# A change to a kernel

A Trainium2 kernel in raw Bass. Each change is traced through the code before it is run; then its result is given, and at the end why.

## The inputs

The reference program's inputs, by name, type and shape:

~~~text
L0_attn_x: float32 [1, 2048, 128]
L0_attn_Wq: float32 [128, 128]
L0_attn_Wk: float32 [128, 128]
L0_attn_Wv: float32 [128, 128]
L0_attn_Wo: float32 [128, 128]
L0_attn_Wf1: float32 [128, 8]
L0_attn_Wf2: float32 [8, 128]
L0_attn_Wg1: float32 [128, 8]
L0_attn_Wg2: float32 [8, 128]
L0_attn_norm_weight: float32 [128]
L0_ffn_gate_w: float32 [8, 128]
L0_ffn_we_gate: float32 [8, 128, 344]
L0_ffn_we_up: float32 [8, 128, 344]
L0_ffn_we_down: float32 [8, 344, 128]
L0_ffn_sw_gate: float32 [128, 344]
L0_ffn_sw_up: float32 [128, 344]
L0_ffn_sw_down: float32 [344, 128]
~~~

## The kernel

This version passes the check below. Parts that the changes do not touch are left out, as marked.

~~~python
from contextlib import ExitStack
import concourse.bass as bass
from concourse import mybir
P = 128
F32 = mybir.dt.float32
F32R = mybir.dt.float32r
I32 = mybir.dt.int32
ALU = mybir.AluOpType
ACT = mybir.ActivationFunctionType
AX_X = mybir.AxisListType.X
CHUNK = 512
TILES = CHUNK // P
EPS = 1e-5
RSQRT_MAGIC = 0x5F3759DF
NEWTON_STEPS = 3
def build(nc, x, Wq, Wk, Wv, Wo, Wf1, Wf2, Wg1, Wg2, norm_weight, gate_w,
          we_gate, we_up, we_down, sw_gate, sw_up, sw_down, out):
    _, TOKENS, E = x.shape
    D = Wf1.shape[1]
    HEADS = E // D
    NE, _, FD = we_gate.shape
    NX = NE + 1
    CHUNKS = TOKENS // CHUNK
    SCALE = float(D) ** -0.5
    ROWS = [(j, min(P, FD - j)) for j in range(0, FD, P)]
    NJ = len(ROWS)
# ... lines 27 to 32 stand in the diff
            return ctx.enter_context(nc.sbuf_tensor(name, shape, dt))
        def bank(name):
            return ctx.enter_context(nc.psum_tensor(name, [P, CHUNK], F32))
        def sem(name):
            return ctx.enter_context(nc.semaphore(name))
        w_out = sb("w_out", [P, E])
# ... lines 39 to 41 left out
        norm_w = sb("norm_w", [P, 1])
# ... lines 43 to 46 left out
        vrep_hi = sb("vrep_hi", [P, D, E], F32R)
        vrep_lo = sb("vrep_lo", [P, D, E], F32R)
# ... lines 49 to 52 left out
        down_hi = sb("down_hi", [P, NX, NJ, E], F32R)
        down_lo = sb("down_lo", [P, NX, NJ, E], F32R)
        ident = sb("ident", [P, P])
        head_of = sb("head_of", [P, HEADS])
# ... lines 57 to 71 stand in the diff
        k = sb("k", [P, CHUNK])
        f = sb("f", [P, CHUNK])
        g = sb("g", [P, CHUNK])
        state = sb("state", [P, 2, CHUNK])
# ... lines 76 to 78 left out
        qs_lo = sb("qs_lo", [P, 2, CHUNK], F32R)
        og = sb("og", [P, CHUNK])
        rs_rows = sb("rs_rows", [HEADS, CHUNK])
# ... lines 82 to 92 stand in the diff
        ff = sb("ff", [P, 2 * CHUNK])
        ff_hi = sb("ff_hi", [P, 2 * CHUNK], F32R)
        ff_lo = sb("ff_lo", [P, 2 * CHUNK], F32R)
        xs = sb("xs", [P, 2, CHUNK])
        xs_hi = sb("xs_hi", [P, 2, CHUNK], F32R)
        xs_lo = sb("xs_lo", [P, 2, CHUNK], F32R)
        sg = sb("sg", [P, 2, CHUNK])
        h = sb("h", [P, 2, CHUNK])
        h_hi = sb("h_hi", [P, 3, CHUNK], F32R)
        h_lo = sb("h_lo", [P, 3, CHUNK], F32R)
# ... lines 103 to 109 stand in the diff
        up_ps = [bank("up_ps0"), bank("up_ps1")]
        y_ps = bank("y_ps")
        w_ps = bank("w_ps")
        a_ps = bank("a_ps")
        o_ps = bank("o_ps")
        a_tok = a_ps[:].rearrange("p (i e) -> p i e", e=E)
        w_tok = w_ps[:].rearrange("p (i e) -> p i e", e=E)
        x_in_landed = [sem(f"x_in_landed{c}") for c in range(CHUNKS)]
        attn_w_landed = sem("attn_w_landed")
        small_w_landed = sem("small_w_landed")
        expert_landed = [sem(f"expert_landed{e}") for e in range(NX)]
        out_stored = sem("out_stored")
        pool_const = sem("pool_const")
# ... lines 123 to 129 stand in the diff
        attn_w_hi = sem("attn_w_hi")
        attn_w_ready = sem("attn_w_ready")
# ... lines 132 to 134 left out
        xn_made = sem("xn_made")
# ... lines 136 to 142 left out
        og_made = sem("og_made")
        sq_made = sem("sq_made")
        sq_summed = sem("sq_summed")
        rs_made = sem("rs_made")
        rs_turned = sem("rs_turned")
        rs_copied = sem("rs_copied")
        rs_spread = sem("rs_spread")
        on_made = sem("on_made")
        attn_projected = sem("attn_projected")
        attn_read = sem("attn_read")
        x2n_made = sem("x2n_made")
        x2_turned = sem("x2_turned")
        x2_copied = sem("x2_copied")
        x2_lo_made = sem("x2_lo_made")
        logits_made = sem("logits_made")
        z_made = sem("z_made")
        exp_made = sem("exp_made")
        cw_made = sem("cw_made")
        cw_turned = sem("cw_turned")
        cw_hi_made = sem("cw_hi_made")
        cw_lo_made = sem("cw_lo_made")
        v_spread = sem("v_spread")
        kv_made = sem("kv_made")
        scanned = sem("scanned")
# ... lines 167 to 170 left out
        qs_summed = sem("qs_summed")
        cw_spread = sem("cw_spread")
        xs_made = sem("xs_made")
        xs_hi_made = sem("xs_hi_made")
        xs_lo_made = sem("xs_lo_made")
        gate_done = sem("gate_done")
        up_done = sem("up_done")
        silu_done = sem("silu_done")
        h_made = sem("h_made")
        h_hi_made = sem("h_hi_made")
        h_lo_made = sem("h_lo_made")
        down_done = sem("down_done")
        y_copied = sem("y_copied")
# ... lines 184 to 190 stand in the diff
                eng.wait_ge(s, value)
        def cols(c):
            return bass.ds(c * CHUNK, CHUNK)
        def ff_cols(c):
            return bass.ds((c % 2) * CHUNK, CHUNK)
        def tile_of(buf, c, i):
            return buf[:, bass.ds(c * TILES + i, 1), :].squeeze(1)
        def tiles(c):
            return bass.ds(c * TILES, TILES)
        def three(out_ap, w_hi, w_lo, v_hi, v_lo, start=True, stop=True):
# ... lines 201 to 206 stand in the diff
            def load_expert(n):
                landed = expert_landed[n]
                gate, up, down = ((sw_gate, sw_up, sw_down) if n == 0
                                  else (we_gate[n - 1], we_up[n - 1], we_down[n - 1]))
                s = n % STAGE
                if n >= STAGE:
                    sp.wait_ge(expert_lo, n - STAGE + 1)
# ... lines 214 to 223 left out
            for i, w in enumerate((Wq, Wk, Wv)):
                sp.dma_start(raw_qkv[:, i, :], w).then_inc(attn_w_landed, 16)
            load_expert(0)
            for c in range(1, CHUNKS):
                sp.dma_start(x_res[:, c * TILES:(c + 1) * TILES, :],
                             x_tok[:, c * TILES:(c + 1) * TILES, :]).then_inc(x_in_landed[c], 16)
            for n in range(1, NX):
                load_expert(n)
# ... lines 232 to 238 stand in the diff
            nc.gpsimd.memset(ident[:], 0.0)
            nc.gpsimd.memset(head_of[:], 1.0)
            nc.gpsimd.memset(head_rows[:], 1.0)
# ... lines 242 to 257 left out
            nc.gpsimd.affine_select(out=pick_expert_f, in_=pick_expert_f, compare_op=ALU.not_equal,
                                    fill=1.0, base=-LO, pattern=[[-1, NE], [0, P]],
# ... lines 260 to 269 stand in the diff
                    pool.nop(nofuse=True)
                    nc.gpsimd.tensor_copy(carry[:, v:v + 1], state[:, v % 2, CHUNK - 1:CHUNK]).then_inc(carried, 1)
# ... lines 272 to 299 stand in the diff
            act.dma_start(raw_fg1[:, 1, :], Wg1).then_inc(small_w_landed, 16)
# ... lines 301 to 303 left out
            act.dma_start(norm_w[:], norm_weight.rearrange("(p a) -> p a", a=1)).then_inc(small_w_landed, 16)
# ... lines 305 to 311 stand in the diff
                    copy(xn_hi[:], a_ps[:]).then_inc(xn_hi_made, 1)
                if s == 2:
                    act.wait_ge(qk_projected, c + 1)
                    atleast(act, qs_made, D * c)
                    nc.scalar.activation(q[:], a_ps[:], ACT.Silu)
                    nc.scalar.activation(k[:], o_ps[:], ACT.Silu).then_inc(qk_made, 1)
                if s == 3:
                    act.wait_ge(fg_projected, c + 1)
                    atleast(act, og_made, c)
                    nc.scalar.activation(f[:], a_ps[:], ACT.Sigmoid)
                    nc.scalar.activation(g[:], o_ps[:], ACT.Sigmoid).then_inc(fg_made, 1)
                if 5 <= s < 5 + D:
                    v = s - 5
# ... lines 325 to 345 stand in the diff
                if s == 25:
# ... lines 347 to 410 stand in the diff
                    link(chain, c, nc.vector.tensor_tensor(t, t, mh, ALU.mult))
                    last = nc.vector.scalar_tensor_tensor(y, t, 1.5, y, ALU.add, ALU.mult)
# ... lines 413 to 444 stand in the diff
                                            ALU.subtract).then_inc(xn_lo_made, 1)
                if 4 <= s < 4 + D:
                    v = s - 4
                    if v == 0:
# ... lines 449 to 459 stand in the diff
                    nc.vector.tensor_tensor(qs[:, v % 2, :], state[:, v % 2, :], q[:], ALU.mult).then_inc(qs_made, 1)
                if s == 13:
# ... lines 462 to 526 stand in the diff
                atleast(dve, h_lo_made, STEPS * c + max(n - 1, 0))
                nc.vector.tensor_tensor(h[0:r, n % 2, :], sg[0:r, n % 2, :], up_ps[n % 2][0:r, :],
                                        ALU.mult).then_inc(h_made, 1)
# ... lines 530 to 549 stand in the diff
            vl = vrep_lo[:].rearrange("p v (h k) -> p v h k", k=D)
# ... lines 551 to 563 left out
            nc.vector.tensor_tensor(proj_lo[:, 2:4, :], fg, proj_hi[:, 2:4, :].bitcast(F32),
                                    ALU.subtract).then_inc(attn_w_ready, 1)
            nc.vector.memset(pick_v[:].bitcast(F32), 0.0).then_inc(pick_copied, 1)
            dve.wait_ge(pick_copied, 1)
            dve.wait_ge(consts_made, 1)
# ... lines 569 to 598 stand in the diff
                if s == 2:
                    pe.wait_ge(xn_lo_made, c + 1)
# ... lines 601 to 607 stand in the diff
                        pe.wait_ge(attn_w_ready, 2)
                    pe.wait_ge(qk_made, c + 1)
                    three(a_ps[:], proj_hi[:, 2, :], proj_lo[:, 2, :], xn_hi[:], xn_lo[:])
                    three(o_ps[:], proj_hi[:, 3, :], proj_lo[:, 3, :], xn_hi[:], xn_lo[:]).then_inc(fg_projected, 1)
                if 4 <= s < 4 + D:
# ... lines 613 to 667 stand in the diff
                e, j = divmod(n, NJ)
                pe.wait_ge(h_lo_made, STEPS * c + n + 1)
                if n == 0:
# ... lines 671 to 677 stand in the diff
                x_hi, x_lo = ff_hi[:, half], ff_lo[:, half]
# ... lines 679 to 692 stand in the diff
                      x_hi, x_lo).then_inc(gate_done, 1)
                if e >= 1:
                    pe.wait_ge(xs_lo_made, NE * c + e)
                    u_hi, u_lo = xs_hi[:, (e - 1) % 2, :], xs_lo[:, (e - 1) % 2, :]
                else:
                    u_hi, u_lo = x_hi, x_lo
                atleast(pe, h_made, STEPS * c + max(n - 1, 0))
                three(up_ps[n % 2][0:r, :], gu_hi[:, e, 1, row:row + r], gu_lo[:, e, 1, row:row + r],
# ... lines 701 to 714 stand in the diff
                turn(a_ps[0:D, i * E:(i + 1) * E], raw_fg1[:, i, :])
            turn(a_ps[:, 2 * E:2 * E + NE], raw_route[:], NE).then_inc(small_turned, 1)
            pe.wait_ge(small_copied, 1)
            for i in range(2):
# ... lines 719 to 734 stand in the diff
    import numpy as np
# ... lines 736 to 748 left out
~~~

## The check

Each version is built for the chip and then run in the instruction-level simulator with its race detector on. The run must end, and the outputs must be finite and agree with the reference within bounds. A version can fail by a data race, a semaphore race, a deadlock, NaN or inf, wrong values, a read of memory that it has not written, or a refusal by the build. The simulator fills memory that was never written with NaN and refuses most reads of bytes that still belong to an earlier tile.

## Change 1, to the kernel above

~~~diff
--- before.py
+++ after.py
@@ -27,6 +27,14 @@
     STEPS = NX * NJ
     LO = 32
     STAGE = 2
+    HEAD = 5
+    EARLY_AT = {0: [0, 1], 1: [2], 2: [3], 4: [4], 7: [5], 8: [6], 10: [7], 12: [8], 13: [9], 16: [10],
+                18: [11], 19: [12], 20: [13]}
+    LATE_AT = {1: [14], 2: [15], 3: [16], 5: [17], 6: [18], 8: [19], 9: [20], 11: [21], 12: [22], 15: [23],
+               17: [24], 19: [25]}
+    END_AT = {STEPS - HEAD + 1: [0], STEPS - HEAD + 2: [1], STEPS - HEAD + 3: [2], STEPS - HEAD + 4: [3]}
+    EARLY, LATE = range(0, 14), range(14, 26)
+    LATE_STEP = {stage: slot + HEAD for slot, stages in LATE_AT.items() for stage in stages}
     assert E == P and TOKENS % CHUNK == 0 and STEPS % 3 == 0 and NE % 2 == 0
     with ExitStack() as ctx:
         def sb(name, shape, dt=F32):
@@ -57,15 +65,17 @@
         head_rows = sb("head_rows", [HEADS, P])
         pick_v = sb("pick_v", [P, D, E], F32R)
         pick_expert = sb("pick_expert", [LO + NE, NE, P], F32R)
-        order = sb("order", [P, TILES, NE])
         x_res = sb("x_res", [P, TOKENS // P, E])
-        stats = sb("stats", [P, TILES, 6])
+        stats = sb("stats", [P, TOKENS // P, 6])
+        x_mom = sb("x_mom", [P, TOKENS // P, 2])
+        x_rs = sb("x_rs", [P, TOKENS // P])
         moments = sb("moments", [P, TILES, 2])
         var_eps = sb("var_eps", [P, TILES * HEADS])
         minus_half = sb("minus_half", [P, TILES * HEADS])
         rs = sb("rs", [P, TILES * HEADS])
         newton = sb("newton", [P, TILES * HEADS])
         xn = sb("xn", [P, TILES, E])
+        an = sb("an", [P, TILES, E])
         xn_hi = sb("xn_hi", [P, CHUNK], F32R)
         xn_lo = sb("xn_lo", [P, CHUNK], F32R)
         q = sb("q", [P, CHUNK])
@@ -82,11 +92,11 @@
         turns = sb("turns", [P, CHUNK])
         z = sb("z", [P, TILES, NE])
         ez = sb("ez", [P, TILES, NE])
-        prob = sb("prob", [P, TILES, NE])
-        rest = sb("rest", [P, TILES, NE])
+        prob = sb("prob", [P, TILES, 2 * NE])
+        rest = sb("rest", [P, TILES, 2 * NE])
+        best = sb("best", [P, TILES, 8])
+        keys = sb("keys", [P, TILES, 8])
         cand = sb("cand", [P, TILES, NE])
-        first = sb("first", [P, TILES, NE])
-        second = sb("second", [P, TILES, NE])
         cw = sb("cw", [P, TILES, NE])
         top = sb("top", [P, 8, TILES])
         cw_rows = sb("cw_rows", [LO + NE, 2 * CHUNK], F32R)
@@ -103,7 +113,6 @@
         y_t = sb("y_t", [P, CHUNK])
         y_stats = sb("y_stats", [P, TILES, 6])
         y_mom = sb("y_mom", [P, TILES, 2])
-        x_out = sb("x_out", [P, TILES, E])
         raw_qkv = y_t[:, 0:3 * E].rearrange("p (w e) -> p w e", w=3)
         pick_expert_f = xs[0:LO + NE].rearrange("p a b -> p (a b)").rearrange("p (e m) -> p e m", e=NE)
         gate_ps = [bank("gate_ps0"), bank("gate_ps1")]
@@ -123,7 +132,7 @@
         consts_made = sem("consts_made")
         stage_cleared = sem("stage_cleared")
         cw_cleared = sem("cw_cleared")
-        picks_made = sem("picks_made")
+        keys_made = sem("keys_made")
         small_turned = sem("small_turned")
         small_copied = sem("small_copied")
         fg_composed = sem("fg_composed")
@@ -184,7 +193,8 @@
         y_turned = sem("y_turned")
         y_read = sem("y_read")
         x_out_made = sem("x_out_made")
-        attn_chain = sem("attn_chain")
+        x_chain = sem("x_chain")
+        late_chain = sem("late_chain")
         y_chain = sem("y_chain")
         def atleast(eng, s, value):
             if not (isinstance(value, int) and value <= 0):
@@ -201,6 +211,48 @@
             nc.tensor.matmul(out_ap, w_hi, v_hi, start=start, stop=False)
             nc.tensor.matmul(out_ap, w_hi, v_lo, start=False, stop=False)
             return nc.tensor.matmul(out_ap, w_lo, v_hi, start=False, stop=stop)
+        def round_of(c, feed_forward, late, early, end):
+            for slot in range(STEPS):
+                n = slot + HEAD
+                if n < STEPS:
+                    feed_forward(n, c, late is not None)
+                else:
+                    feed_forward(n - STEPS, c + 1, late is not None)
+                for stage in EARLY_AT.get(slot, []) if early else []:
+                    early(stage, c + 2)
+                for stage in LATE_AT.get(slot, []) if late else []:
+                    late(stage, c + 1)
+                for stage in END_AT.get(slot, []):
+                    end(stage, c)
+        def program(eng, feed_forward, late, early, end, expert=None, late_counted=None):
+            split = 0
+            for stage in EARLY:
+                early(stage, 0)
+                if expert and stage in (1, 3, 11, 12):
+                    expert(split)
+                    split += 1
+            for stage in EARLY:
+                if stage + LATE[0] in LATE:
+                    late(stage + LATE[0], 0)
+                early(stage, 1)
+                if expert and stage % 2 == 1 and split < NX:
+                    expert(split)
+                    split += 1
+            if late_counted:
+                late_counted()
+            for n in range(HEAD):
+                feed_forward(n, 0, False)
+            with eng.Fori(0, CHUNKS - 2) as c:
+                round_of(c, feed_forward, late, early, end)
+            round_of(CHUNKS - 2, feed_forward, late, None, end)
+            for n in range(HEAD, STEPS):
+                feed_forward(n, CHUNKS - 1, False)
+            for n in range(2):
+                feed_forward(n, CHUNKS, False)
+            for stage in range(4):
+                end(stage, CHUNKS - 1)
+        def spread_bank(c, v):
+            return gate_ps[0] if isinstance(c, int) and c < 2 and v % 2 else a_ps
         block = ctx.enter_context(nc.Block())
         @block.sync
         def _(sp):
@@ -232,7 +284,7 @@
             out_tok = out[0].rearrange("(i p) e -> p i e", p=P)
             with sp.Fori(0, CHUNKS) as c:
                 sp.wait_ge(x_out_made, c + 1)
-                sp.dma_start(out_tok[:, tiles(c), :], x_out[:]).then_inc(out_stored, 16)
+                sp.dma_start(out_tok[:, tiles(c), :], x_res[:, tiles(c), :]).then_inc(out_stored, 16)
             sp.wait_ge(out_stored, 16 * CHUNKS)
         @block.gpsimd
         def _(pool):
@@ -260,10 +312,9 @@
                                     channel_multiplier=1).then_inc(consts_made, 1)
             nc.gpsimd.memset(raw_down[:], 0.0).then_inc(stage_cleared, 1)
             nc.gpsimd.memset(cw_rows[:].bitcast(F32), 0.0).then_inc(cw_cleared, 1)
-            for e in range(NE):
-                last = nc.gpsimd.memset(order[:, :, e:e + 1], float(NE - e))
-            last.then_inc(picks_made, 1)
-            def attention(s, c):
+            nc.gpsimd.memset(prob[:, :, NE:2 * NE], -1.0)
+            nc.gpsimd.memset(keys[:], -1.0).then_inc(keys_made, 1)
+            def early(s, c):
                 if 5 <= s < 5 + D:
                     v = s - 5
                     pool.wait_ge(scanned, D * c + v + 1)
@@ -272,28 +323,29 @@
                     pool.wait_ge(qs_hi_made, D * c + v + 1)
                     nc.gpsimd.tensor_tensor(qs_lo[:, v % 2, :], qs[:, v % 2, :], qs_hi[:, v % 2, :].bitcast(F32),
                                             ALU.subtract).then_inc(qs_lo_made, 1)
-            def split_low(n, c):
-                pool.wait_ge(h_hi_made, STEPS * c + n + 1)
-                nc.gpsimd.tensor_tensor(h_lo[:, n % 3, :], h[:, n % 2, :], h_hi[:, n % 3, :].bitcast(F32),
-                                        ALU.subtract).then_inc(h_lo_made, 1)
-            def expert_low(n):
+            def late(s, c):
+                pass
+            def end(s, c):
+                pass
+            def feed_forward(n, c, beside):
+                if n >= 1 or not (isinstance(c, int) and c == 0):
+                    before = (n - 1) % STEPS
+                    pool.wait_ge(h_hi_made, STEPS * c + n)
+                    nc.gpsimd.tensor_tensor(h_lo[:, before % 3, :], h[:, before % 2, :],
+                                            h_hi[:, before % 3, :].bitcast(F32),
+                                            ALU.subtract).then_inc(h_lo_made, 1)
+                e, j = divmod(n, NJ)
+                if j == 1 and e < NE and not (isinstance(c, int) and c == CHUNKS):
+                    pool.wait_ge(xs_hi_made, NE * c + e + 1)
+                    nc.gpsimd.tensor_tensor(xs_lo[:, e % 2, :], xs[:, e % 2, :], xs_hi[:, e % 2, :].bitcast(F32),
+                                            ALU.subtract).then_inc(xs_lo_made, 1)
+            def expert(n):
                 pool.wait_ge(expert_hi, n + 1)
                 s = n % STAGE
                 nc.gpsimd.tensor_tensor(gu_lo[:, n], raw_gu[:, s], gu_hi[:, n].bitcast(F32), ALU.subtract)
                 nc.gpsimd.tensor_tensor(down_lo[:, n], raw_down[:, s], down_hi[:, n].bitcast(F32),
                                         ALU.subtract).then_inc(expert_lo, 1)
-            for s in range(STEPS):
-                attention(s, 0)
-                if s % 2 == 0 and s // 2 < NX:
-                    expert_low(s // 2)
-            with pool.Fori(0, CHUNKS - 1) as c:
-                for n in range(STEPS):
-                    if n >= 1:
-                        split_low(n - 1, c)
-                    attention(n, c + 1)
-                split_low(STEPS - 1, c)
-            for n in range(STEPS):
-                split_low(n, CHUNKS - 1)
+            program(pool, feed_forward, late, early, end, expert)
         @block.scalar
         def _(act):
             act.dma_start(raw_fg1[:, 0, :], Wf1).then_inc(small_w_landed, 16)
@@ -305,7 +357,7 @@
             act.dma_start(w_out[:], Wo).then_inc(small_w_landed, 16)
             def copy(dst, src):
                 return nc.scalar.activation(dst, src, ACT.Copy)
-            def attention(s, c):
+            def early(s, c):
                 if s == 1:
                     act.wait_ge(xn_turned, c + 1)
                     atleast(act, v_spread, D * c)
@@ -325,21 +377,21 @@
                     act.wait_ge(qs_made, D * c + v + 1)
                     atleast(act, qs_summed, D * c + v - 1)
                     copy(qs_hi[:, v % 2, :], qs[:, v % 2, :]).then_inc(qs_hi_made, 1)
+            def late(s, c):
                 if s == 14:
                     act.wait_ge(og_made, c + 1)
-                    atleast(act, sq_summed, c)
+                    atleast(act, logits_made, c)
                     nc.scalar.activation(turns[:], og[:], ACT.Square).then_inc(sq_made, 1)
                 if s == 15:
                     act.wait_ge(rs_turned, c + 1)
                     atleast(act, rs_spread, c)
-                    copy(rs_rows[:], a_ps[0:HEADS, :]).then_inc(rs_copied, 1)
+                    copy(rs_rows[:], w_ps[0:HEADS, :]).then_inc(rs_copied, 1)
                 if s == 21:
                     act.wait_ge(x2_turned, c + 1)
-                    atleast(act, down_done, STEPS * (c - 1))
                     half = ff_cols(c)
-                    copy(turns[:], a_ps[:])
-                    copy(ff[:, half], a_ps[:])
-                    copy(ff_hi[:, half], a_ps[:]).then_inc(x2_copied, 1)
+                    copy(turns[:], w_ps[:])
+                    copy(ff[:, half], w_ps[:])
+                    copy(ff_hi[:, half], w_ps[:]).then_inc(x2_copied, 1)
                 if s == 23:
                     act.wait_ge(z_made, c + 1)
                     nc.scalar.activation(ez[:], z[:], ACT.Exp).then_inc(exp_made, 1)
@@ -347,64 +399,55 @@
                     act.wait_ge(cw_turned, c + 1)
                     if isinstance(c, int):
                         act.wait_ge(cw_cleared, 1)
-                    copy(cw_rows[0:NE, ff_cols(c)], a_ps[0:NE, :]).then_inc(cw_hi_made, 1)
-            def high(n, c):
-                act.wait_ge(h_made, STEPS * c + n + 1)
-                atleast(act, down_done, STEPS * c + max(n - 2, 0))
-                copy(h_hi[:, n % 3, :], h[:, n % 2, :]).then_inc(h_hi_made, 1)
-            def feed_forward(n, c):
-                act.wait_ge(gate_done, STEPS * c + n + 1)
-                atleast(act, h_made, STEPS * c + max(n - 1, 0))
-                r = ROWS[n % NJ][1]
-                nc.scalar.activation(sg[0:r, n % 2, :], gate_ps[n % 2][0:r, :], ACT.Silu).then_inc(silu_done, 1)
-                if n >= 1:
-                    high(n - 1, c)
+                    copy(cw_rows[0:NE, ff_cols(c)], w_ps[0:NE, :]).then_inc(cw_hi_made, 1)
+            def feed_forward(n, c, beside):
+                if not (isinstance(c, int) and c == CHUNKS):
+                    act.wait_ge(gate_done, STEPS * c + n + 1)
+                    atleast(act, h_made, STEPS * c + max(n - 1, 0))
+                    r = ROWS[n % NJ][1]
+                    nc.scalar.activation(sg[0:r, n % 2, :], gate_ps[n % 2][0:r, :], ACT.Silu).then_inc(silu_done, 1)
+                elif n == 1:
+                    return
+                if n >= 1 or not (isinstance(c, int) and c == 0):
+                    before = (n - 1) % STEPS
+                    act.wait_ge(h_made, STEPS * c + n)
+                    atleast(act, down_done, STEPS * c + n - 3)
+                    copy(h_hi[:, before % 3, :], h[:, before % 2, :]).then_inc(h_hi_made, 1)
                 e, j = divmod(n, NJ)
                 if j == 1 and e < NE:
                     act.wait_ge(xs_made, NE * c + e + 1)
-                    atleast(act, up_done, STEPS * c + max(NJ * (e - 1) + NJ, 0) if e >= 2 else STEPS * c)
+                    atleast(act, up_done, STEPS * c + (NJ * e if e >= 2 else 0))
                     copy(xs_hi[:, e % 2, :], xs[:, e % 2, :]).then_inc(xs_hi_made, 1)
-            def feed_forward_end(c):
-                high(STEPS - 1, c)
-                act.wait_ge(down_done, STEPS * (c + 1))
-                atleast(act, y_turned, c)
-                copy(y_t[:], y_ps[:]).then_inc(y_copied, 1)
-            def expert_high(n):
+            def end(s, c):
+                if s == 0:
+                    act.wait_ge(down_done, STEPS * (c + 1))
+                    copy(y_t[:], y_ps[:]).then_inc(y_copied, 1)
+            def expert(n):
                 act.wait_ge(expert_landed[n], 64)
                 if n == 0:
                     act.wait_ge(stage_cleared, 1)
                 s = n % STAGE
                 copy(gu_hi[:, n], raw_gu[:, s])
                 copy(down_hi[:, n], raw_down[:, s]).then_inc(expert_hi, 1)
-            for s in range(STEPS):
-                attention(s, 0)
-                if s % 2 == 0 and s // 2 < NX:
-                    expert_high(s // 2)
-            with act.Fori(0, CHUNKS - 1) as c:
-                for n in range(STEPS):
-                    feed_forward(n, c)
-                    attention(n, c + 1)
-                feed_forward_end(c)
-            for n in range(STEPS):
-                feed_forward(n, CHUNKS - 1)
-            feed_forward_end(CHUNKS - 1)
+            program(act, feed_forward, late, early, end, expert)
         @block.vector
         def _(dve):
-            Y_LINKS = 3 + 2 + 3 * NEWTON_STEPS
+            Y_LINKS = 3 + 1 + 3 * NEWTON_STEPS + 1
             per_chunk = {y_chain: Y_LINKS}
             done = {}
+            rounds = {}
             def link(chain, c, ins):
+                if rounds.get(chain) is not c:
+                    rounds[chain] = c
+                    if chain is not x_chain:
+                        done[chain] = 0
                 done[chain] = done.get(chain, 0) + 1
                 ins.then_inc(chain, 1)
                 dve.wait_ge(chain, c * per_chunk.get(chain, 0) + done[chain])
-            def finish(chain):
-                per_chunk[chain] = done.pop(chain)
-            def rsqrt(chain, c, n):
-                v, y, t, mh = var_eps[:, 0:n], rs[:, 0:n], newton[:, 0:n], minus_half[:, 0:n]
+            def rsqrt(chain, c, out_ap, n):
+                v, y, t, mh = var_eps[:, 0:n], out_ap, newton[:, 0:n], minus_half[:, 0:n]
                 nc.vector.tensor_scalar(mh, v, -0.5, None, ALU.mult)
-                link(chain, c, nc.vector.tensor_scalar(t.bitcast(I32), v.bitcast(I32), 1, None,
-                                                       ALU.logical_shift_right))
-                link(chain, c, nc.vector.tensor_scalar(y.bitcast(I32), t.bitcast(I32), -1.0, float(RSQRT_MAGIC),
+                link(chain, c, nc.vector.tensor_scalar(y.bitcast(I32), v.bitcast(I32), -0.5, float(RSQRT_MAGIC),
                                                        ALU.mult, ALU.add))
                 for step in range(NEWTON_STEPS):
                     link(chain, c, nc.vector.tensor_tensor(t, y, y, ALU.mult))
@@ -413,32 +456,39 @@
                     if step < NEWTON_STEPS - 1:
                         link(chain, c, last)
                 return last
-            def tile_stats(chain, c, src, st, mom, read=None):
-                for i in range(TILES):
-                    last = nc.vector.bn_stats(st[:, i, :], src(i))
+            def tile_stats(chain, c, src, mom, count=TILES):
+                for i in range(count):
+                    last = nc.vector.bn_stats(stats[:, i, :], src(i))
                 link(chain, c, last)
                 dve.nop(nofuse=True)
+                for i in range(count):
+                    last = nc.vector.bn_aggr(mom[:, i, :], stats[:, i, :])
+                link(chain, c, last)
+                link(chain, c, nc.vector.tensor_scalar(var_eps[:, 0:count], mom[:, 0:count, 1], EPS, None,
+                                                       ALU.add))
+            def normalise(dst, src, mean, rstd):
                 for i in range(TILES):
-                    last = nc.vector.bn_aggr(mom[:, i, :], st[:, i, :])
-                link(chain, c, last)
-                link(chain, c, nc.vector.tensor_scalar(var_eps[:, 0:TILES], mom[:, :, 1], EPS, None, ALU.add))
-            def normalise(dst, src, mom):
-                for i in range(TILES):
-                    last = nc.vector.tensor_scalar(dst[:, i, :], src(i), mom[:, i, 0:1], rs[:, i:i + 1],
+                    last = nc.vector.tensor_scalar(dst[:, i, :], src(i), mean(i), rstd(i),
                                                    ALU.subtract, ALU.mult)
                 return last
+            def mean(i):
+                return moments[:, i, 0:1]
+            def rstd(i):
+                return rs[:, i:i + 1]
             def spread(ap):
                 return ap.unsqueeze(2).to_broadcast([P, TILES, NE])
-            def attention(s, c):
-                def lk(ins):
-                    link(attn_chain, c, ins)
+            def early(s, c):
                 if s == 0:
-                    if isinstance(c, int):
-                        dve.wait_ge(x_in_landed[c], 16)
-                    tile_stats(attn_chain, c, lambda i: tile_of(x_res, c, i), stats, moments)
-                    lk(rsqrt(attn_chain, c, TILES))
+                    if isinstance(c, int) and c < 2:
+                        at, count = (0, TILES) if c == 0 else (TILES, TOKENS // P - TILES)
+                        for landed in x_in_landed[0:1] if c == 0 else x_in_landed[1:]:
+                            dve.wait_ge(landed, 16)
+                        tile_stats(x_chain, 0, lambda i: x_res[:, at + i, :], x_mom[:, at:at + count, :], count)
+                        link(x_chain, 0, rsqrt(x_chain, 0, x_rs[:, at:at + count], count))
                     atleast(dve, xn_turned, c)
-                    normalise(xn, lambda i: tile_of(x_res, c, i), moments).then_inc(xn_made, 1)
+                    normalise(xn, lambda i: tile_of(x_res, c, i),
+                              lambda i: x_mom[:, bass.ds(c * TILES + i, 1), 0:1].squeeze(1),
+                              lambda i: x_rs[:, bass.ds(c * TILES + i, 1)]).then_inc(xn_made, 1)
                 if s == 1:
                     dve.wait_ge(xn_hi_made, c + 1)
                     nc.vector.tensor_tensor(xn_lo[:], a_ps[:], xn_hi[:].bitcast(F32),
@@ -449,11 +499,12 @@
                         dve.wait_ge(qk_made, c + 1)
                         dve.wait_ge(fg_made, c + 1)
                     dve.wait_ge(v_spread, D * c + v + 1)
-                    nc.vector.tensor_tensor(a_ps[:], a_ps[:], k[:], ALU.mult).then_inc(kv_made, 1)
+                    kv = spread_bank(c, v)
+                    nc.vector.tensor_tensor(kv[:], kv[:], k[:], ALU.mult).then_inc(kv_made, 1)
                     dve.wait_ge(kv_made, D * c + v + 1)
                     atleast(dve, carried, D * c + v - 1)
                     first_state = 0.0 if isinstance(c, int) and c == 0 else carry[:, v:v + 1]
-                    nc.vector.tensor_tensor_scan(state[:, v % 2, :], f[:], a_ps[:], first_state,
+                    nc.vector.tensor_tensor_scan(state[:, v % 2, :], f[:], kv[:], first_state,
                                                  ALU.mult, ALU.add).then_inc(scanned, 1)
                     dve.wait_ge(scanned, D * c + v + 1)
                     atleast(dve, qs_lo_made, D * c + v - 1)
@@ -462,65 +513,67 @@
                     dve.wait_ge(qs_summed, D * c + D)
                     nc.vector.scalar_tensor_tensor(og[:], o_ps[:], SCALE, g[:], ALU.mult,
                                                    ALU.mult).then_inc(og_made, 1)
+            def late(s, c):
+                def lk(ins):
+                    link(late_chain, c, ins)
                 if s == 14:
                     dve.wait_ge(sq_summed, c + 1)
-                    lk(nc.vector.tensor_scalar(var_eps[:], a_ps[:, 0:TILES * HEADS], 1.0 / D, EPS,
+                    lk(nc.vector.tensor_scalar(var_eps[:], w_ps[:, 0:TILES * HEADS], 1.0 / D, EPS,
                                                ALU.mult, ALU.add))
-                    rsqrt(attn_chain, c, TILES * HEADS).then_inc(rs_made, 1)
+                    rsqrt(late_chain, c, rs[:], TILES * HEADS).then_inc(rs_made, 1)
                 if s == 16:
                     dve.wait_ge(rs_spread, c + 1)
-                    nc.vector.scalar_tensor_tensor(turns[:], og[:], norm_w[:], o_ps[:], ALU.mult,
+                    nc.vector.scalar_tensor_tensor(turns[:], og[:], norm_w[:], w_ps[:], ALU.mult,
                                                    ALU.mult).then_inc(on_made, 1)
                 if s == 17:
                     dve.wait_ge(attn_projected, c + 1)
-                    tile_stats(attn_chain, c, lambda i: a_tok[:, i, :], stats, moments)
+                    tile_stats(late_chain, c, lambda i: w_tok[:, i, :], moments)
                 if s == 18:
-                    lk(rsqrt(attn_chain, c, TILES))
-                    lk(normalise(xn, lambda i: a_tok[:, i, :], moments))
-                    lk(nc.vector.tensor_tensor(x_res[:, tiles(c), :], xn[:], x_res[:, tiles(c), :],
+                    lk(rsqrt(late_chain, c, rs[:, 0:TILES], TILES))
+                    normalise(an, lambda i: w_tok[:, i, :], mean, rstd).then_inc(attn_read, 1)
+                    dve.wait_ge(attn_read, c + 1)
+                    lk(nc.vector.tensor_tensor(x_res[:, tiles(c), :], an[:], x_res[:, tiles(c), :],
                                                ALU.add))
                 if s == 19:
-                    tile_stats(attn_chain, c, lambda i: tile_of(x_res, c, i), stats, moments)
+                    tile_stats(late_chain, c, lambda i: tile_of(x_res, c, i), moments)
                 if s == 20:
-                    lk(rsqrt(attn_chain, c, TILES))
-                    normalise(xn, lambda i: tile_of(x_res, c, i), moments).then_inc(x2n_made, 1)
+                    lk(rsqrt(late_chain, c, rs[:, 0:TILES], TILES))
+                    normalise(an, lambda i: tile_of(x_res, c, i), mean, rstd).then_inc(x2n_made, 1)
                 if s == 21:
                     dve.wait_ge(x2_copied, c + 1)
                     half = ff_cols(c)
-                    nc.vector.tensor_tensor(ff_lo[:, half], a_ps[:],
-                                            ff_hi[:, half].bitcast(F32), ALU.subtract).then_inc(x2_lo_made, 1)
+                    nc.vector.tensor_tensor(ff_lo[:, half], w_ps[:], ff_hi[:, half].bitcast(F32),
+                                            ALU.subtract).then_inc(x2_lo_made, 1)
                 if s == 22:
                     dve.wait_ge(logits_made, c + 1)
-                    logits = o_ps[:, 0:TILES * NE].rearrange("p (i e) -> p i e", e=NE)
+                    logits = w_ps[:, 0:TILES * NE].rearrange("p (i e) -> p i e", e=NE)
                     lk(nc.vector.tensor_reduce(top[:, 0, :], logits, AX_X, ALU.max))
                     nc.vector.tensor_tensor(z[:], logits, spread(top[:, 0, :]), ALU.subtract).then_inc(z_made, 1)
                 if s == 23:
                     dve.wait_ge(exp_made, c + 1)
                     lk(nc.vector.tensor_reduce(top[:, 1, :], ez[:], AX_X, ALU.add))
                     lk(nc.vector.reciprocal(top[:, 2, :], top[:, 1, :]))
-                    lk(nc.vector.tensor_tensor(prob[:], ez[:], spread(top[:, 2, :]), ALU.mult))
-                    place(lk, prob, top[:, 3, :], top[:, 4, :], first)
-                    lk(nc.vector.scalar_tensor_tensor(rest[:], first[:], -2.0, prob[:], ALU.mult, ALU.add))
+                    lk(nc.vector.tensor_tensor(prob[:, :, 0:NE], ez[:], spread(top[:, 2, :]), ALU.mult))
+                    for i in range(TILES):
+                        last = nc.vector.max(best[:, i, :], prob[:, i, 0:NE])
+                    lk(last)
+                    nc.vector.tensor_copy(keys[:, :, 0:2], best[:, :, 0:2])
+                    lk(nc.vector.tensor_tensor(top[:, 3, :], best[:, :, 0], best[:, :, 1], ALU.add))
                 if s == 24:
-                    place(lk, rest, top[:, 5, :], top[:, 6, :], second)
-                    lk(nc.vector.tensor_tensor(cand[:], first[:], second[:], ALU.add))
-                    lk(nc.vector.tensor_tensor(cand[:], cand[:], prob[:], ALU.mult))
-                    lk(nc.vector.tensor_reduce(top[:, 7, :], cand[:], AX_X, ALU.add))
-                    lk(nc.vector.tensor_scalar(top[:, 0, :], top[:, 7, :], 1e-20, None, ALU.add))
-                    lk(nc.vector.reciprocal(top[:, 1, :], top[:, 0, :]))
-                    nc.vector.tensor_tensor(cw[:], cand[:], spread(top[:, 1, :]), ALU.mult).then_inc(cw_made, 1)
+                    for i in range(TILES):
+                        nc.vector.match_replace(rest[:, i, :], keys[:, i, :], prob[:, i, :], 0.0)
+                    lk(nc.vector.tensor_scalar(top[:, 4, :], top[:, 3, :], 1e-20, None, ALU.add))
+                    nc.vector.tensor_tensor(cand[:], prob[:, :, 0:NE], rest[:, :, 0:NE], ALU.subtract)
+                    lk(nc.vector.reciprocal(top[:, 5, :], top[:, 4, :]))
+                    nc.vector.tensor_tensor(cw[:], cand[:], spread(top[:, 5, :]), ALU.mult).then_inc(cw_made, 1)
                 if s == 25:
                     dve.wait_ge(cw_hi_made, c + 1)
-                    nc.vector.tensor_tensor(cw_rows[LO:LO + NE, ff_cols(c)], a_ps[0:NE, :],
+                    nc.vector.tensor_tensor(cw_rows[LO:LO + NE, ff_cols(c)], w_ps[0:NE, :],
                                             cw_rows[0:NE, ff_cols(c)].bitcast(F32),
                                             ALU.subtract).then_inc(cw_lo_made, 1)
-            def place(lk, values, largest, rank, mask):
-                lk(nc.vector.tensor_reduce(largest, values[:], AX_X, ALU.max))
-                lk(nc.vector.tensor_tensor(cand[:], values[:], spread(largest), ALU.is_equal))
-                lk(nc.vector.tensor_tensor(cand[:], cand[:], order[:], ALU.mult))
-                lk(nc.vector.tensor_reduce(rank, cand[:], AX_X, ALU.max))
-                lk(nc.vector.tensor_tensor(mask[:], cand[:], spread(rank), ALU.is_equal))
-            def feed_forward(n, c):
+            def feed_forward(n, c, beside):
+                if isinstance(c, int) and c == CHUNKS:
+                    return
                 r = ROWS[n % NJ][1]
                 dve.wait_ge(silu_done, STEPS * c + n + 1)
                 dve.wait_ge(up_done, STEPS * c + n + 1)
@@ -530,20 +583,22 @@
                 e, j = divmod(n, NJ)
                 if j == 0 and e < NE:
                     dve.wait_ge(cw_spread, NE * c + e + 1)
+                    atleast(dve, xs_lo_made, NE * c + e - 1)
                     nc.vector.tensor_tensor(xs[:, e % 2, :], ff[:, ff_cols(c)], w_ps[:],
                                             ALU.mult).then_inc(xs_made, 1)
-                if j == 1 and e < NE:
-                    dve.wait_ge(xs_hi_made, NE * c + e + 1)
-                    nc.vector.tensor_tensor(xs_lo[:, e % 2, :], xs[:, e % 2, :], xs_hi[:, e % 2, :].bitcast(F32),
-                                            ALU.subtract).then_inc(xs_lo_made, 1)
-            def feed_forward_end(c):
-                dve.wait_ge(y_turned, c + 1)
-                tile_stats(y_chain, c, lambda i: w_tok[:, i, :], y_stats, y_mom)
-                link(y_chain, c, rsqrt(y_chain, c, TILES))
-                atleast(dve, out_stored, 16 * c)
-                normalise(x_out, lambda i: w_tok[:, i, :], y_mom).then_inc(y_read, 1)
-                dve.wait_ge(y_read, c + 1)
-                nc.vector.tensor_tensor(x_out[:], x_out[:], x_res[:, tiles(c), :], ALU.add).then_inc(x_out_made, 1)
+            def end(s, c):
+                if s == 1:
+                    dve.wait_ge(y_turned, c + 1)
+                    tile_stats(y_chain, c, lambda i: a_tok[:, i, :], moments)
+                if s == 2:
+                    link(y_chain, c, rsqrt(y_chain, c, rs[:, 0:TILES], TILES))
+                if s == 3:
+                    link(y_chain, c, normalise(an, lambda i: a_tok[:, i, :], mean, rstd))
+                    nc.vector.tensor_tensor(x_res[:, tiles(c), :], an[:], x_res[:, tiles(c), :],
+                                            ALU.add).then_inc(x_out_made, 1)
+            def late_counted():
+                per_chunk[late_chain] = done[late_chain]
+                done.clear()
             dve.wait_ge(attn_w_landed, 48)
             v_cols = raw_qkv[:, 2, :].rearrange("p (h v) -> p v h", v=D).unsqueeze(3).to_broadcast([P, D, HEADS, D])
             vh = vrep_hi[:].rearrange("p v (h k) -> p v h k", k=D)
@@ -569,30 +624,16 @@
             for v in range(D):
                 nc.vector.tensor_copy(pick_v[:, v, :].rearrange("p (h w) -> p h w", w=D)[:, :, v], head_of[:])
             nc.vector.tensor_copy(pick_expert[:], pick_expert_f).then_inc(pick_copied, 1)
-            dve.wait_ge(picks_made, 1)
-            for s in range(STEPS):
-                attention(s, 0)
-            finish(attn_chain)
-            for c in range(1, CHUNKS):
-                dve.wait_ge(x_in_landed[c], 16)
-            with dve.Fori(0, CHUNKS - 1) as c:
-                for n in range(STEPS):
-                    feed_forward(n, c)
-                    attention(n, c + 1)
-                feed_forward_end(c)
-                done.clear()
-            for n in range(STEPS):
-                feed_forward(n, CHUNKS - 1)
-            feed_forward_end(CHUNKS - 1)
-            assert done[y_chain] == Y_LINKS
+            dve.wait_ge(keys_made, 1)
+            program(dve, feed_forward, late, early, end, None, late_counted)
         @block.tensor
         def _(pe):
             def turn(dst, src, rows=P):
                 return nc.tensor.transpose(dst, src, ident[0:rows, 0:rows])
-            def attention(s, c):
+            def early(s, c):
                 if s == 1:
                     pe.wait_ge(xn_made, c + 1)
-                    atleast(pe, cw_lo_made, c)
+                    atleast(pe, scanned, D * c)
                     for i in range(TILES):
                         last = turn(a_tok[:, i, :], xn[:, i, :])
                     last.then_inc(xn_turned, 1)
@@ -601,7 +642,7 @@
                     if isinstance(c, int):
                         pe.wait_ge(attn_w_ready, 1)
                     three(a_ps[:], proj_hi[:, 0, :], proj_lo[:, 0, :], xn_hi[:], xn_lo[:])
-                    atleast(pe, z_made, c)
+                    atleast(pe, og_made, c)
                     three(o_ps[:], proj_hi[:, 1, :], proj_lo[:, 1, :], xn_hi[:], xn_lo[:]).then_inc(qk_projected, 1)
                 if s == 3:
                     if isinstance(c, int):
@@ -613,55 +654,63 @@
                     v = s - 4
                     if v == 0:
                         pe.wait_ge(fg_made, c + 1)
-                    atleast(pe, scanned, D * c + v)
-                    three(a_ps[:], vrep_hi[:, v, :], vrep_lo[:, v, :], xn_hi[:], xn_lo[:]).then_inc(v_spread, 1)
+                    ring = 2 if isinstance(c, int) and c < 2 else 1
+                    atleast(pe, scanned, D * c + max(v + 1 - ring, 0))
+                    three(spread_bank(c, v)[:], vrep_hi[:, v, :], vrep_lo[:, v, :], xn_hi[:],
+                          xn_lo[:]).then_inc(v_spread, 1)
                 if 6 <= s < 6 + D:
                     v = s - 6
                     if v == 0 and isinstance(c, int):
                         pe.wait_ge(pick_copied, 2)
                     pe.wait_ge(qs_lo_made, D * c + v + 1)
                     nc.tensor.matmul(o_ps[:], pick_v[:, v, :], qs_hi[:, v % 2, :], start=(v == 0), stop=False)
-                    last = nc.tensor.matmul(o_ps[:], pick_v[:, v, :], qs_lo[:, v % 2, :], start=False,
-                                            stop=(v == D - 1))
-                    last.then_inc(qs_summed, 1)
+                    nc.tensor.matmul(o_ps[:], pick_v[:, v, :], qs_lo[:, v % 2, :], start=False,
+                                     stop=(v == D - 1)).then_inc(qs_summed, 1)
+            def late(s, c):
+                def xs_read():
+                    if not (isinstance(c, int) and c == 0):
+                        pe.wait_ge(xs_made, NE * (c - 1) + LATE_STEP[s] // NJ + 1)
                 if s == 14:
                     pe.wait_ge(sq_made, c + 1)
-                    pe.wait_ge(scanned, D * c + D)
-                    for i in range(TILES):
-                        last = nc.tensor.matmul(a_ps[:, i * HEADS:(i + 1) * HEADS], turns[:, i * P:(i + 1) * P],
+                    xs_read()
+                    for i in range(TILES):
+                        last = nc.tensor.matmul(w_ps[:, i * HEADS:(i + 1) * HEADS], turns[:, i * P:(i + 1) * P],
                                                 head_of[:], start=True, stop=True)
                     last.then_inc(sq_summed, 1)
                 if s == 15:
                     pe.wait_ge(rs_made, c + 1)
                     for i in range(TILES):
-                        last = turn(a_ps[0:HEADS, i * P:(i + 1) * P], rs[:, i * HEADS:(i + 1) * HEADS])
+                        last = turn(w_ps[0:HEADS, i * P:(i + 1) * P], rs[:, i * HEADS:(i + 1) * HEADS])
                     last.then_inc(rs_turned, 1)
                 if s == 16:
                     pe.wait_ge(rs_copied, c + 1)
-                    pe.wait_ge(og_made, c + 1)
-                    nc.tensor.matmul(o_ps[:], head_rows[:], rs_rows[:], start=True, stop=True).then_inc(rs_spread, 1)
+                    xs_read()
+                    nc.tensor.matmul(w_ps[:], head_rows[:], rs_rows[:], start=True, stop=True).then_inc(rs_spread, 1)
                 if s == 17:
                     pe.wait_ge(on_made, c + 1)
-                    for i in range(TILES):
-                        last = nc.tensor.matmul(a_tok[:, i, :], turns[:, i * P:(i + 1) * P], w_out[:],
+                    xs_read()
+                    for i in range(TILES):
+                        last = nc.tensor.matmul(w_tok[:, i, :], turns[:, i * P:(i + 1) * P], w_out[:],
                                                 start=True, stop=True)
                     last.then_inc(attn_projected, 1)
                 if s == 21:
                     pe.wait_ge(x2n_made, c + 1)
-                    for i in range(TILES):
-                        last = turn(a_tok[:, i, :], xn[:, i, :])
+                    xs_read()
+                    for i in range(TILES):
+                        last = turn(w_tok[:, i, :], an[:, i, :])
                     last.then_inc(x2_turned, 1)
                 if s == 22:
-                    pe.wait_ge(x2_copied, c + 1)
-                    for i in range(TILES):
-                        last = nc.tensor.matmul(o_ps[:, i * NE:(i + 1) * NE], turns[:, i * P:(i + 1) * P],
+                    pe.wait_ge(x2_lo_made, c + 1)
+                    xs_read()
+                    for i in range(TILES):
+                        last = nc.tensor.matmul(w_ps[:, i * NE:(i + 1) * NE], turns[:, i * P:(i + 1) * P],
                                                 route_t[:], start=True, stop=True)
                     last.then_inc(logits_made, 1)
                 if s == 25:
                     pe.wait_ge(cw_made, c + 1)
-                    pe.wait_ge(x2_lo_made, c + 1)
-                    for i in range(TILES):
-                        last = turn(a_ps[0:NE, i * P:(i + 1) * P], cw[:, i, :])
+                    xs_read()
+                    for i in range(TILES):
+                        last = turn(w_ps[0:NE, i * P:(i + 1) * P], cw[:, i, :])
                     last.then_inc(cw_turned, 1)
             def down(n, c):
                 r = ROWS[n % NJ][1]
@@ -671,7 +720,11 @@
                     atleast(pe, y_copied, c)
                 three(y_ps[:], down_hi[0:r, e, j, :], down_lo[0:r, e, j, :], h_hi[0:r, n % 3, :],
                       h_lo[0:r, n % 3, :], start=(n == 0), stop=(n == STEPS - 1)).then_inc(down_done, 1)
-            def feed_forward(n, c):
+            bank_left = {3: on_made, 4: attn_read, 6: z_made}
+            def feed_forward(n, c, beside):
+                if isinstance(c, int) and c == CHUNKS:
+                    down(STEPS - 2 + n, c - 1)
+                    return
                 e, j = divmod(n, NJ)
                 row, r = ROWS[j]
                 half = ff_cols(c)
@@ -679,14 +732,15 @@
                 if n == 0:
                     pe.wait_ge(x2_lo_made, c + 1)
                     pe.wait_ge(cw_lo_made, c + 1)
-                    atleast(pe, y_read, c)
-                if j == 0:
+                if j == 0 and isinstance(c, int) and c == 0 or n >= HEAD and j == 0:
                     pe.wait_ge(expert_lo, e + 1)
                 if j == 0 and e < NE:
                     if e >= 1:
                         pe.wait_ge(xs_made, NE * c + e)
+                    if beside and e in bank_left:
+                        pe.wait_ge(bank_left[e], c + 2)
                     pe.nop(nofuse=True)
-                    nc.tensor.matmul(w_ps[:], pick_expert[:, e, :], cw_rows[:, ff_cols(c)],
+                    nc.tensor.matmul(w_ps[:], pick_expert[:, e, :], cw_rows[:, half],
                                      start=True, stop=True).then_inc(cw_spread, 1)
                 atleast(pe, silu_done, STEPS * c + max(n - 1, 0))
                 three(gate_ps[n % 2][0:r, :], gu_hi[:, e, 0, row:row + r], gu_lo[:, e, 0, row:row + r],
@@ -701,14 +755,15 @@
                       u_hi, u_lo).then_inc(up_done, 1)
                 if n >= 2:
                     down(n - 2, c)
-            def feed_forward_end(c):
-                down(STEPS - 2, c)
-                down(STEPS - 1, c)
-                pe.wait_ge(y_copied, c + 1)
-                pe.wait_ge(xs_made, NE * (c + 1))
-                for i in range(TILES):
-                    last = turn(w_tok[:, i, :], y_t[:, i * P:(i + 1) * P])
-                last.then_inc(y_turned, 1)
+                elif not (isinstance(c, int) and c == 0):
+                    down(STEPS - 2 + n, c - 1)
+            def end(s, c):
+                if s == 1:
+                    pe.wait_ge(y_copied, c + 1)
+                    pe.wait_ge(scanned, D * min(c + 3, CHUNKS) if isinstance(c, int) else D * (c + 3))
+                    for i in range(TILES):
+                        last = turn(a_tok[:, i, :], y_t[:, i * P:(i + 1) * P])
+                    last.then_inc(y_turned, 1)
             pe.wait_ge(small_w_landed, 16 * 7)
             pe.wait_ge(consts_made, 1)
             for i in range(2):
@@ -719,16 +774,7 @@
                 last = nc.tensor.matmul(o_ps[:, i * E:(i + 1) * E], fg1_t[:, i, :], raw_fg2[:, i, :],
                                         start=True, stop=True)
             last.then_inc(fg_composed, 1)
-            for s in range(STEPS):
-                attention(s, 0)
-            with pe.Fori(0, CHUNKS - 1) as c:
-                for n in range(STEPS):
-                    feed_forward(n, c)
-                    attention(n, c + 1)
-                feed_forward_end(c)
-            for n in range(STEPS):
-                feed_forward(n, CHUNKS - 1)
-            feed_forward_end(CHUNKS - 1)
+            program(pe, feed_forward, late, early, end)
 _INS = ["x", "Wq", "Wk", "Wv", "Wo", "Wf1", "Wf2", "Wg1", "Wg2", "norm_weight"]
 _FFN = ["gate_w", "we_gate", "we_up", "we_down", "sw_gate", "sw_up", "sw_down"]
 def kernel(**inputs):
~~~

### Trace

1. The diff, hunk by hunk.
 - Constants: `HEAD`, `EARLY_AT`, `LATE_AT`, `END_AT` and `LATE_STEP`, which is slot + 5.
 - Buffers: `stats` is widened; `x_mom`, `x_rs`, `an`, `best` and `keys` are new; `prob` and `rest` become 2·NE wide; `order`, `first`, `second` and `x_out` go.
 - Semaphores: `keys_made`, `x_chain` and `late_chain` replace `picks_made` and `attn_chain`.
 - `round_of`, `program` and `spread_bank`: three chunks now overlap, with early on c+2, late on c+1 and feed-forward on c.
 - sync: the store reads `x_res`.
 - gpsimd: memsets for `prob` padding and `keys`; `xs_lo` moves here.
 - scalar: late copies read `w_ps`; `high` runs one step behind.
 - vector: `link` resets its count by object identity; `rsqrt` is shortened; max and match_replace select the top two.
 - tensor: late matmuls go to `w_ps`, with `xs_read()` and `bank_left`; the y turn goes to `a_ps`.

2. Sizes. `pick_expert_f` folds `xs[0:LO + NE]`, 2·512 = 1024 columns, into `(e m)` with e=NE, and is copied to `pick_expert`, whose m is P=128. So NE = 8 and NX = 9. The old loop ran stages up to 25 inside `range(STEPS)`, so STEPS is at least 26 and NJ at least 3. `bank_left = {3: on_made, 4: attn_read, 6: z_made}` decides the intended NJ. With NJ=3, stage 16 lies at n=8, just before the spread at n=9 (e=3); stage 18 at n=11, before n=12 (e=4); stage 22 at n=17, before n=18 (e=6). All three match. With NJ=4 the e=3 spread would come at n=12, after stage 17 has filled `w_ps` at n=10, and `on_made` would not guard it. So NJ = 3 and STEPS = 27.

3. Prologue, `spread_bank`. Chunks 0 and 1 put odd v in `gate_ps[0]`. Can feed_forward(0, 0) overwrite it before chunk 1's v=7 scan has read it? `cw_lo_made` ≥ 1 is raised by late(25, 0), before vector issues early(11, 1), so that wait is too weak. But tensor's early(13, 1) waits `qs_lo_made` ≥ 16, which follows `qs_made` and thus the v=7 scan. That line closes it. The two-bank ring waits `scanned` ≥ 8c+v-1: v=2 waits for v=0's scan of `a_ps`, correct.

4. The y turn into `a_ps` at slot 24. It waits `scanned` ≥ 8(c+3), every scan of chunk c+2, and early stage 11 sits at slot 16. Can the next early(1) overwrite `a_ps` while vector still reads y? Tensor waits `xn_made` there, raised after `link(y_chain, c, normalise(an, ...))` has been waited on. Closed.

5. New operands. `match_replace` reads `keys` and `prob` padding, both memset by gpsimd before `keys_made`, which vector awaits. `best` is written by max before the copy to `keys[:, :, 0:2]`. The max input has 8 elements. The -0.5 multiply on an int32 view runs in fp32, since the Trainium skill's VectorE page says integers are exact only below 2^24; this only makes a slightly rougher seed for three Newton steps. gpsimd's new `xs_lo` touches SBUF only.

6. `link` in the loop: `if rounds.get(chain) is not c: ... done[chain] = 0`. `round_of` calls `late(stage, c + 1)`, so each stage evaluates a new expression. If that makes a new object, the count restarts at every stage: stage 17's first wait would ask (c+1)·per_chunk + 1, already reached by stage 14's increments, and bn_aggr would follow bn_stats with no effective wait. The Trainium skill's VectorE page says the drain does not make a same-engine read after write safe. Whether the expression objects are shared is decided by builder code not printed, so this stands as a possible race.

7. `xs_read()`: `pe.wait_ge(xs_made, NE * (c - 1) + LATE_STEP[s] // NJ + 1)`. Trips for late chunk 1, beside feed-forward chunk 0:
 - stage 14: slot 1, n=6, asks 6//3+1 = 3. Spread e=2 was issued at n=6, so count 3 is reachable.
 - stage 16: n=8, asks 3. Stage 17: n=10, asks 4; spread e=3 at n=9. Reachable.
 - stage 21: n=16, asks 6; e=5 at n=15. Stage 22: n=17, asks 6. Reachable.
 - stage 25: slot 19, n=24, asks 24//3+1 = 9.

8. Can `xs_made` reach 9 there? Vector increments it only under `if j == 0 and e < NE`, so e=0..7, eight per chunk, the last at n=21. At n=24, e=8, and neither tensor nor vector takes the spread branch. Chunk 0 therefore leaves exactly 8.

9. Who could give the ninth? Vector's feed_forward(0, 1), at slot 22 of the same round, which first needs `cw_spread` ≥ 9. Tensor issues that spread in its own feed_forward(0, 1), also slot 22, after the blocked stage 25 in its program order. That step also waits `cw_lo_made` ≥ 2, which follows vector's late(25, 1), which waits `cw_hi_made`, which waits `cw_turned`: the very turn held behind `xs_read()`. The circle is closed.

10. Is there an escape for the first trip? The guard skips only an integer chunk 0, done in the prologue. Round 0 of the `Fori` calls late with a symbolic c+1 equal to 1, so the wait is emitted; other rounds have the same form, 8(c+1)+1 against 8(c+1) available.

11. Engine states then: tensor waits for `xs_made` 9; scalar late(25) waits for `cw_turned` 2; vector late(25) waits for `cw_hi_made` 2; gpsimd soon runs out of `h_hi_made`; sync waits for `x_out_made`. Nothing outside can raise `xs_made`.

12. Weighing. The stage 25 wait asks one more than the chunk's spreads can supply, on every schedule, in the first loop round. The identity reset could show as a data race at slot 5, earlier, but rests on unseen expression identity. The prologue and the bank hand-overs traced hold. The forecast is a hang.

Verdict before the run: it deadlocks (chance of passing: 4 in 100).

### Result

The version failed with a data race.

~~~text
RaceCondition: Single-core race (core 0)
READ(stats) without proper synchronization with prior op WRITE(stats) which is DVE instruction #254, but this READ is only synchronized with DVE instructions through #251.
Prior Instruction I-2128 : DVE BNStats wait:S[attn_projected]>=R[DVE_tmp_1925] out=[dt.float32@stats_set:[[96, 128], [1, 6]]] in=[dt.float32@w_ps_set:[[512, 128], [1, 128]]] 
Current Instruction I-2134 : DVE BNStatsAggregate out=[dt.float32@moments_set:[[8, 128], [1, 2]]] in=[dt.float32@stats_set:[[96, 128], [1, 6]]] 
~~~

## Trying a fix

Step 6 found it: bn_aggr (I-2134), synchronized only through DVE #251, reads the `stats` that BNStats #254 (I-2128), in stage 17, wrote. One `c + 1` object must serve the whole round. The stage 25 count in steps 7 to 11 also needs capping at `NE`.

~~~diff
--- before.py
+++ after.py
@@ -213,4 +213,5 @@
             return nc.tensor.matmul(out_ap, w_lo, v_hi, start=False, stop=stop)
         def round_of(c, feed_forward, late, early, end):
+            late_chunk = c + 1
             for slot in range(STEPS):
                 n = slot + HEAD
@@ -222,5 +223,5 @@
                     early(stage, c + 2)
                 for stage in LATE_AT.get(slot, []) if late else []:
-                    late(stage, c + 1)
+                    late(stage, late_chunk)
                 for stage in END_AT.get(slot, []):
                     end(stage, c)
@@ -670,5 +671,5 @@
                 def xs_read():
                     if not (isinstance(c, int) and c == 0):
-                        pe.wait_ge(xs_made, NE * (c - 1) + LATE_STEP[s] // NJ + 1)
+                        pe.wait_ge(xs_made, NE * (c - 1) + min(LATE_STEP[s] // NJ + 1, NE))
                 if s == 14:
                     pe.wait_ge(sq_made, c + 1)
~~~

The identity test in `link` now resets `late_chain` once per round, so stage 17 asks for the counts after stage 14's. The y rounds already pass one object, and integer rounds compare cached integers. Capped at `NE`, stage 25 waits for the last spread's reader, which exists, and no ninth spread touches `w_ps`. The risk is another hidden race or ring in the three-chunk overlap; the traced hand-overs of `w_ps`, `a_ps` and `an` hold. Chance of passing: 77 in 100.

The patched version deadlocked.

~~~text
DeadlockException: Deadlock detected!
simulate(): machine quiescent with 6 timeline(s) still parked — deadlock:
  The program has branches, so an instruction said to be still to come may never run.
  Core 0: PL is stuck at I-615 (TensorTensor, kernel.py:335): h_hi_made (Sem174) is 108 and must be >= 109. Everything found on this core that adds to it has run; ACT I-1486 (Activation, kernel.py:360) is the last in program order.
  Core 0: DVE is stuck at I-4798 (EventSemaphore, just after kernel.py:598): barrier_Pool_Activation_PE_DVE_SP_release (Sem97) is 0 and must be >= 1. PL I-4803 (EventSemaphore) would add 4, but comes 4 instructions after I-615, where PL is stuck.
  Core 0: SP is stuck at I-4800 (EventSemaphore): barrier_Pool_Activation_PE_DVE_SP_release (Sem97) is 0 and must be >= 1. PL I-4803 (EventSemaphore) would add 4, but comes 4 instructions after I-615, where PL is stuck.
[cut]
~~~

### A second try, on top of the first

The first fault is gone: the run passed the `stats` race and the stage 25 ring, and a tail fault they hid now shows. PL at I-615 needs `h_hi_made` 109, but it is 108. With 27 steps, 108 is four whole chunks, so `CHUNKS` is 4. `program` has near its end `for n in range(2): feed_forward(n, CHUNKS, False)`. On gpsimd, n = 0 waits for 108 and splits the last step; n = 1 waits for 109. The scalar side returns at `elif n == 1`, so its last increment, ACT I-1486, is number 108. DVE and SP stand only at the closing barrier behind PL; the message is cut after them. The change's gpsimd `feed_forward` lacks that return. It must return too, since no step 109 exists. Tensor rightly uses both tail calls for its last two `down` steps, and vector returns from both.

~~~diff
--- before.py
+++ after.py
@@ -330,4 +330,6 @@
                 pass
             def feed_forward(n, c, beside):
+                if isinstance(c, int) and c == CHUNKS and n == 1:
+                    return
                 if n >= 1 or not (isinstance(c, int) and c == 0):
                     before = (n - 1) % STEPS
~~~

Gpsimd now makes exactly 108 low splits, which is what the last `down` waits for, and then reaches the barrier that held DVE and SP. No other wait asks for a split beyond 108, and the tail call for n = 0 is unchanged. DVE and SP had already reached the closing barrier, so the output chain had run. What remains is a value error, likely only in the shortened rsqrt seed or the top-two selection, and the traced operands look sound. Chance of passing: 90 in 100.

The patched version passed the check.

The run confirms the three repairs together, on the simulator, not on a chip; neither the `min` nor the shared object was run alone. The patch cures the faults and keeps the order of the three overlapping chunks. The shared object gives back the late chain's waits on vector's own work, the `min` lowers a count that could not be met where it stood, and the return drops a wait for a step that does not exist. The first try's "must serve the whole round" is too strong: `done[late_chain]` could also be set to 0 once, at stage 14. Its "traced hand-overs" of `an` claim too much: step 4 followed `an` only inside vector's y work, not from vector to tensor. The printed lines show no further place to mend.

## Why change 1 failed

On a semaphore that is never cleared or lowered, as here, a build-time wait value has to count every increment that the semaphore gets up to and including the one waited for. Here the base is `c * per_chunk`, so the counter has to run on through the whole chunk. Before the change, `done` was never reset between stages: `finish(attn_chain)` fixed the prologue's total, and `done.clear()` stood once, at the end of the loop body. Stage 14 raises `late_chain` ten times (one for `var_eps`, nine in `rsqrt`), so the restarted count left stage 17 asking for base plus 1, 2 and 3. With one object for the round the waits ask for 11 to 13.

The second rule: a wait may ask only for increments that some engine's program makes and can reach while the waiter stands. The ninth `xs_made` breaks the second half, and `h_hi_made` 109 breaks the first. A guard that ends the work in one engine's tail has to be matched in an engine whose wait there asks for the increment that it leaves out.

The Trainium skill's VectorE page decides the chip: the drain does not make a same-engine read after write safe. It also says one intervening op removes the staleness, and the reported pair likely has three. But the restart also disarms adjacent pairs, such as `bn_aggr` to `var_eps` and the stage 18 `rsqrt`, so harm is likely (not run).

The trace in hindsight. Step 6 had the cause and the place, then left it as a possible race because expression identity was unseen. Step 12 ranked it below the hang. Yet `late(stage, c + 1)` evaluates a new sum per call, and the test with `is` resets once a chunk only if one object is shared. Slot 5 comes before slot 19, so the race is met first. Step 6 did not count stage 14's ten increments, which show that all of stage 17's waits were stale.

The hang of steps 7 to 11 is sound on the printed lines. The patched version caps the count at `NE`, though no run met that hang by itself.

Step 4 misplaces early stage 11: `EARLY_AT` has `16: [10]` and `18: [11]`, so stage 11 sits at slot 18, which is still before the y turn at slot 24, and its conclusion holds.

No step visited gpsimd's tail, where the first try's run hung. Setting its waits beside the scalar side's `elif n == 1: return` would have shown it by reading alone, and the first try missed it too.

To carry over. When a build-time wait counter is reset by comparing loop indices with `is`, check whether each call passes a fresh expression such as `c + 1`, and recompute the wait values stage by stage. Rank faults by the slot where each is met. Then count every engine's increments against its waiters' demands in the tail as well as in the loop.
